# A change to a kernel

A Trainium2 kernel in Tile. Each change is traced through the code before it is run; then its result is given, and at the end why.

## The inputs

The reference program's inputs, by name, type and shape:

~~~text
L0_attn_hidden_states: float32 [1, 2048, 512]
L0_attn_q_w: float32 [512, 512]
L0_attn_q_b: float32 [512]
L0_attn_k_w: float32 [512, 512]
L0_attn_k_b: float32 [512]
L0_attn_v_w: float32 [512, 512]
L0_attn_v_b: float32 [512]
L0_attn_o_w: float32 [512, 512]
L0_attn_o_b: float32 [512]
L0_ffn_sw1: float32 [256, 512]
L0_ffn_swg: float32 [256, 512]
L0_ffn_sw2: float32 [512, 256]
L0_ffn_rw1: float32 [16, 256, 128]
L0_ffn_rwg: float32 [16, 256, 128]
L0_ffn_rw2: float32 [16, 128, 256]
L0_ffn_Wg: float32 [16, 512]
L0_ffn_Wdown: float32 [128, 512]
L0_ffn_Wup: float32 [512, 128]
L0_ffn_biases: float32 [16]
L1_attn_w_qkv: float32 [512, 1536]
L1_attn_w_out: float32 [512, 512]
L1_attn_q_gamma: float32 [32]
L1_attn_k_gamma: float32 [32]
L1_ffn_w_router: float32 [512]
L1_ffn_wq: float32 [512, 2048]
L1_ffn_bq: float32 [2048]
L1_ffn_wk: float32 [512, 1024]
L1_ffn_bk: float32 [1024]
L1_ffn_wv: float32 [512, 1024]
L1_ffn_bv: float32 [1024]
L1_ffn_wo: float32 [2048, 512]
L1_ffn_w_gate: float32 [512, 2048]
L1_ffn_w_up: float32 [512, 2048]
L1_ffn_w_down: float32 [2048, 512]
L1_ffn_ln1_w: float32 [512]
L1_ffn_ln2_w: float32 [512]
~~~

## The kernel

This version passes the check below. Parts that the changes do not touch are left out, as marked.

~~~python
import math
from contextlib import ExitStack
from itertools import chain
import numpy as np
import concourse.bass as bass
import concourse.tile as tile
from concourse import mybir
from concourse._compat import with_exitstack
from concourse.masks import make_block_diagonal, make_identity
F32 = mybir.dt.float32
BF16 = mybir.dt.bfloat16
AF = mybir.ActivationFunctionType
ALU = mybir.AluOpType
AX = mybir.AxisListType
PSUM = bass.MemoryType.PSUM
P = 128
T = 2048
NT = T // P
D = 512
NC = D // P
HEADS, HD = 16, 32
TB = 512
NTB = T // TB
E, TOPK, LAT, HID = 16, 8, 128, 256
WIN = 1024
NWB = WIN // P + 1
K2 = T // 8
NH2, NKV2, HD2 = 16, 8, 128
INTER = 2048
NEG = -1e30
LOW = -3e38
@with_exitstack
def two_layer_kernel(ctx: ExitStack, tc: tile.TileContext, a: dict, out: bass.AP):
    nc = tc.nc
    V, S, G, PE = nc.vector, nc.scalar, nc.gpsimd, nc.tensor
    cpool = ctx.enter_context(tc.tile_pool(name="consts", bufs=1))
    keep = ctx.enter_context(tc.tile_pool(name="keep", bufs=1))
    def const(shape, name, pool=cpool, dtype=F32):
        return pool.tile(shape, dtype, tag=name, name=name)
# ... lines 40 to 55 left out
    def load(eng, dst, src):
        eng.dma_start(out=dst, in_=src)
    def layernorm_stats(pool, dst, src, name):
        st = pool.tile([P, 6], F32, tag="bnst", name=name)
        V.bn_stats(out=st, in_=src)
        V.bn_aggr(out=dst, in_=st)
    def rsqrt_into(dst, var, eps, scale=1.0):
        S.activation(dst, var, AF.Sqrt, bias=eps, scale=scale)
        V.reciprocal(dst, dst)
    def normed(first, xr, pool):
        n = len(xr)
        mean = mv2[:, first : first + n, 0]
        rs = pool.tile([P, 4], F32, tag="rs2", name=f"rs2_{first}")
        sb = pool.tile([P, 2, 4], F32, tag="sb2", name=f"sb2_{first}")
# ... lines 70 to 72 left out
        for i, xt in enumerate(xr):
            t = first + i
            rows = slice(t * P, (t + 1) * P)
            xn = pool.tile([P, D], F32, tag="xn2", name=f"xn2_{t}")
            V.tensor_scalar(xn, xt, mv2[:, t, 0:1], rs[:, i : i + 1], ALU.subtract, ALU.mult)
            load(nc.sync, xn_d[rows, :], xn)
            sj = pool.tile([P, D], F32, tag="sj", name=f"sj_{t}", bufs=1)
# ... lines 80 to 86 left out
    def transpose4(pool, src_of, dst, name, copy, tag="tr"):
        tp = pool.tile([P, NC, P], F32, tag=tag, name=name)
        for c in range(NC):
            PE.transpose(tp[:, c, :], src_of(c), ident)
        copy(dst, tp)
    def vcopy(o, i):
        V.tensor_copy(o, i)
    def scopy(o, i):
        S.copy(o, i)
    wq_in = ExitStack()
    wq_pool = wq_in.enter_context(tc.tile_pool(name="wqp", bufs=1, side="right"))
# ... lines 98 to 100 left out
    with ExitStack() as l0:
        xp = xp_in.enter_context(tc.tile_pool(name="xp", bufs=1, side="right"))
        w0 = l0.enter_context(tc.tile_pool(name="w0", bufs=1))
        def weight(name, shape, src, pool=w0):
            t = const(shape, name, pool)
            load(nc.sync, t, src)
            return t
# ... lines 108 to 113 left out
        with ExitStack() as p1:
            w1 = p1.enter_context(tc.tile_pool(name="w1", bufs=1))
            wk1 = p1.enter_context(tc.tile_pool(name="wk1", bufs=2))
            ps_kv = p1.enter_context(tc.tile_pool(name="ps_kv", bufs=1, space=PSUM))
            ps1 = p1.enter_context(tc.tile_pool(name="ps1", bufs=2, space=PSUM))
            kc = "(c p) o -> p c o"
            x = {}
            def load_x(t):
                x[t] = wk1.tile([P, D], F32, tag="x", name=f"x_{t}", bufs=8)
                load(nc.sync, x[t], a["x"][t * P : (t + 1) * P, :])
# ... lines 124 to 154 left out
            def stats(lo, hi):
                for t in range(lo, hi):
                    layernorm_stats(wk1, mv[:, t, :], x[t], f"st_{t}")
                rsqrt_into(rstd[:, lo:hi], mv[:, lo:hi, 1], eps5)
            stats(0, 1)
            stats(1, 4)
            def gates(b):
                parts = ps1.tile([P, TB], F32, tag="mm", name=f"pgp_{b}")
# ... lines 163 to 167 left out
                gp = wk1.tile([P, TB], F32, tag="gp", name=f"gp_{b}", bufs=1)
                scopy(gp, parts)
                pg = ps1.tile([P, 4, E], F32, tag="tr", name=f"pg_{b}")
# ... lines 171 to 175 left out
            def ranked(b):
# ... lines 177 to 179 left out
                sc = wk1.tile([P, 4, E], F32, tag="sc", name=f"sc_{b}", bufs=1)
                V.tensor_tensor(sc, pr, rb.unsqueeze(1).to_broadcast([P, 4, E]), ALU.add)
                for i in range(4):
                    other = sc[:, i, :].unsqueeze(1).to_broadcast([P, E, E])
                    own = sc[:, i, :].unsqueeze(2).to_broadcast([P, E, E])
                    gt = wk1.tile([P, E, E], F32, tag="gt", name=f"gt_{b}_{i}")
                    eq = wk1.tile([P, E, E], F32, tag="eq", name=f"eq_{b}_{i}")
# ... lines 187 to 191 left out
            gx = [ps_kv.tile([P, D], F32, tag=f"gx{g}", name=f"gx{g}") for g in range(NC)]
            def gathered(t, kk, xn):
                for g in range(NC):
                    PE.matmul(
                        gx[g], kk[:, g * P : (g + 1) * P], xn, start=t == 0, stop=t == NT - 1
                    )
            before = None
            for t in range(NT):
# ... lines 200 to 225 left out
                xn = wk1.tile([P, D], F32, tag="xn", name=f"xn_{t}", bufs=3)
# ... lines 227 to 234 left out
                pk = ps1.tile([P, D], F32, tag="mm", name=f"pk_{t}")
                for c in range(NC):
                    PE.matmul(pk, xt[:, c, :], k_wT[:, c, :], start=c == 0, stop=c == NC - 1)
                kk = wk1.tile([P, D], F32, tag="kk", name=f"kk_{t}")
                V.tensor_tensor(kk, pk, kb, ALU.add)
                ke = wk1.tile([P, D], F32, tag="ke", name=f"ke_{t}")
# ... lines 241 to 244 left out
                if before is not None:
                    gathered(*before)
                before = t, kk, xn
                if t % 4 == 3 and t < NT - 1:
                    gates(t // 4)
                    ranked(t // 4)
            gathered(*before)
            gs = []
            for g in range(NC):
                gs.append(wk1.tile([P, D], F32, tag="gs", name=f"gs_{g}", bufs=4))
                (vcopy if g % 2 else scopy)(gs[g], gx[g])
            gates(NTB - 1)
            def turned_g(g):
                gT = wk1.tile([P, NC, P], F32, tag="ke", name=f"gT_{g}")
                transpose4(
                    ps1, lambda c: gs[g][:, c * P : (c + 1) * P], gT, f"trg_{g}",
                    scopy,
                )
                return gT
            gT = turned_g(0)
            for g in range(NC):
                cols = slice(g * P, (g + 1) * P)
                this, gT = gT, turned_g(g + 1) if g < NC - 1 else None
                kv = ps1.tile([P, P + 1], F32, tag="mm", name=f"kv_{g}")
# ... lines 269 to 273 left out
                ks = wk1.tile([P, 1], F32, tag="ks", name=f"ks_{g}")
# ... lines 275 to 279 left out
        with ExitStack() as p3:
            wk = p3.enter_context(tc.tile_pool(name="wk3", bufs=2, reuse_waits="tile"))
            ps_acc = p3.enter_context(
                tc.tile_pool(name="ps_acc", bufs=1, space=PSUM, reuse_waits="tile")
            )
            ps = p3.enter_context(tc.tile_pool(name="ps3", bufs=7, space=PSUM, reuse_waits="tile"))
            def mm(name):
                return ps.tile([P, TB], F32, tag="mm", name=name)
            def glu(pa, pg, dst, name):
                r = wk.tile([P, TB], F32, tag="r", name=f"r_{name}")
                S.activation(r, pg, AF.Relu)
                S.activation(r, r, AF.Square)
                V.tensor_tensor(dst, pa, r, ALU.mult)
            class Head:
                def __init__(self, b):
                    self.b = b
                    self.atT = wk.tile([P, NC, TB], F32, tag="atT", name=f"atT_{b}")
                    self.sh = wk.tile([P, 2, TB], F32, tag="sh", name=f"sh_{b}")
                def projected(self, g):
# ... lines 299 to 305 left out
                    qe = wk.tile([P, TB], F32, tag="qe", name=f"qe_{b}_{g}")
                    V.tensor_scalar(qe, pq, q_b[:, g : g + 1], 0.0, ALU.add, ALU.min)
                    qr = wk.tile([P, TB], F32, tag="qr", name=f"qr_{b}_{g}")
                    S.activation(qr, pq, AF.Relu, bias=q_b[:, g : g + 1])
# ... lines 310 to 312 left out
                def divided(self, g, qe, qr):
                    b = self.b
                    pz = mm(f"pz_{b}_{g}")
                    PE.matmul(pz, bdz[:, g, :], qe, start=True, stop=True)
                    V.tensor_scalar_add(qr, pz, 1e-6)
                    V.reciprocal(qr, qr)
                    V.tensor_tensor(self.atT[:, g, :], qe, qr, ALU.mult)
                def latent(self):
                    b = self.b
                    pl = mm(f"pl_{b}")
                    for c in range(NC):
                        PE.matmul(
                            pl, WdT[:, c, :], xnT[b][:, c, :], start=c == 0, stop=c == NC - 1
                        )
                    self.xl = wk.tile([P, TB], F32, tag="xl", name=f"xl_{b}")
                    scopy(self.xl, pl)
                def shared(self, j):
                    b = self.b
                    hb = slice(j * P, (j + 1) * P)
                    pa, pg = mm(f"sa_{b}_{j}"), mm(f"sg_{b}_{j}")
                    for wT, pp in ((swgT, pg), (sw1T, pa)):
                        for c in range(NC):
                            PE.matmul(
                                pp, wT[:, c, hb], xnT[b][:, c, :],
                                start=c == 0, stop=c == NC - 1,
                            )
                    glu(pa, pg, self.sh[:, j, :], f"s{b}_{j}")
                def steps(self):
                    last = self.projected(0)
                    yield
                    self.latent()
                    yield
                    for g in range(1, NC):
                        this = self.projected(g)
                        yield
                        self.divided(*last)
                        last = this
                        if g < NC - 1:
                            self.shared(g - 1)
                        yield
                    self.divided(*last)
                    yield
            def expert_weights():
# ... lines 356 to 361 left out
                for q in range(NTB):
# ... lines 363 to 367 left out
                    ws = wk.tile([E, TB], F32, tag="xw", name=f"ws_{q}", bufs=3)
                    scopy(ws, wp)
                    load(nc.sync, w_d[:, q * TB : (q + 1) * TB], ws)
            def folded():
                for g in range(NC):
                    pb = mm(f"pb_{g}")
                    PE.transpose(pb[:, 0:P], bd[:, g, :], ident)
                    scopy(bd[:, g, :], pb[:, 0:P])
                for g in range(NC):
                    pw = mm(f"pw_{g}")
                    PE.matmul(pw, bd[:, g, :], o_wT[:, g, :], start=True, stop=True)
                    scopy(o_wT[:, g, :], pw)
# ... lines 380 to 388 left out
            for b in range(NTB):
# ... lines 390 to 393 left out
                acc = ps_acc.tile([P, TB], F32, tag="acc", name=f"acc_{b}")
                late = []
                def gathered(behind):
                    while len(late) > behind:
                        e, j, h = late.pop(0)
                        PE.matmul(
                            acc, rw2T[:, j, e, :], h,
                            start=e == 0 and j == 0, stop=e == E - 1 and j == 1,
                        )
                for e in range(E):
                    xw = wk.tile([P, TB], F32, tag="xw", name=f"xw_{b}_{e}", bufs=3)
# ... lines 405 to 408 left out
                    for j in range(2):
# ... lines 410 to 414 left out
                        h = wk.tile([P, TB], F32, tag="h", name=f"h_{b}_{e}_{j}", bufs=4)
                        glu(pa, pg, h, f"e{b}_{e}_{j}")
                        late.append((e, j, h))
                        gathered(2)
                    if e >= 4 or b == 0:
                        next(steps, None)
                gathered(0)
                accT = wk.tile([P, TB], F32, tag="accT", name=f"accT_{b}", bufs=1)
                scopy(accT, acc)
                if b == NTB - 1:
                    xp_in.close()
                    def pool(name, bufs):
                        return p4.enter_context(
                            tc.tile_pool(name=name, bufs=bufs, side="right", reuse_waits="tile")
                        )
                    w4, xq, xt4 = pool("w4", 1), pool("xq", 3), pool("xt4", 3)
                    xnq = {}
                    def load_xn(t):
                        xnq[t] = xq.tile([P, D], F32, tag="xn", name=f"xnq_{t}")
                        load(nc.sync, xnq[t], xn_d[t * P : (t + 1) * P, :])
                    def turned(t, pool, tag):
                        xn = xnq.pop(t)
                        if t + 2 < NT:
                            load_xn(t + 2)
                        xnt = xt4.tile([P, NC, P], F32, tag="xnt", name=f"xnt_{t}")
                        transpose4(
                            pool, lambda c: xn[:, c * P : (c + 1) * P], xnt, f"tr2_{t}", scopy, tag
                        )
                        return xnt
# ... lines 444 to 451 left out
                for i in range(TB // P):
                    t = b * (TB // P) + i
                    xr.append(wk.tile([P, D], F32, tag="xr", name=f"xr_{t}", bufs=4))
                    load(nc.sync, xr[i], res_d[t * P : (t + 1) * P, :])
                for i in range(TB // P):
                    t = b * (TB // P) + i
                    tok = slice(i * P, (i + 1) * P)
                    if t == NT - 1:
                        xnt = turned(0, ps, "mm")
                    po = mm(f"po_{b}_{i}")
                    for g in range(NC):
                        PE.matmul(po, atT[:, g, tok], o_wT[:, g, :], start=g == 0, stop=False)
                    for j in range(2):
                        PE.matmul(po, sh[:, j, tok], sw2T[:, j, :], start=False, stop=False)
                    PE.matmul(po, accT[:, tok], WuT, start=False, stop=True)
                    V.tensor_tensor(xr[i], po, xr[i], ALU.add)
                    layernorm_stats(wk, mv2[:, t, :], xr[i], f"st2_{t}")
                    if b == NTB - 1:
# ... lines 470 to 472 left out
    l1 = ctx.enter_context(tc.tile_pool(name="l1", bufs=1, reuse_waits="tile"))
# ... lines 474 to 502 left out
    qkv = ctx.enter_context(tc.tile_pool(name="qkv", bufs=1, reuse_waits="tile"))
# ... lines 504 to 513 left out
    def maxima(i, ps_a):
        nb = min(i + 1, NWB)
        kb0 = i + 1 - nb
        nch = -(-nb // 4)
        mx, nm, pn = mxs[i % 2], nms[i % 2], parts[i % 2]
        for g in range(NC):
            lo = 0
            for c in range(nch):
                w = nb // nch + (c < nb % nch)
                ks = slice((kb0 + lo) * P, (kb0 + lo + w) * P)
                edge = nb == NWB and c == 0
                last = c == nch - 1
                pS = ps_a.tile([P, 4, 4 * P], F32, tag="a", name=f"pa_{i}_{g}_{c}")
                for h in range(4):
                    r = slice(h * HD, (h + 1) * HD)
                    PE.matmul(
                        pS[:, h, : w * P], qT[r, g, i * P : (i + 1) * P], kT[r, g, ks],
                        start=True, stop=not (edge or last),
                    )
                for h in range(4):
                    if edge:
                        PE.matmul(pS[:, h, 0:P], ident_b, mask_b[:, 0, :], start=False, stop=True)
                    if last:
                        PE.matmul(
                            pS[:, h, (w - 1) * P : w * P], ident_b, mask_b[:, 2, :],
# ... lines 539 to 548 left out
        def turn(pool, tag):
            tn = pool.tile([P, NC, P], BF16, tag=tag, name=f"tn_{i}")
            for g in range(NC):
                PE.transpose(tn[:, g, :], pn[:, g].rearrange("p h d -> p (h d)"), ident_b)
            scopy(negT[:, :, i * P : (i + 1) * P], tn)
        yield turn
    class Steps:
        def __init__(self, ps_a):
            self.ps_a, self.pool, self.tag, self.rate = ps_a, None, None, 0.0
            self.steps, self.now, self.owed, self.done, self.turn = iter(()), -1, 0.0, 0, None
        def place(self, pool, tag, rate):
            self.pool, self.tag, self.rate = pool, tag, rate
        def some(self, below=NT, weight=1.0):
            self.owed += self.rate * weight
            while self.owed >= 1.0 - 1e-6:
                if not self.one(below):
                    self.owed = 0.0
                else:
                    self.owed -= 1.0
# ... lines 568 to 583 left out
        def turned(self):
            if self.turn is not None:
                self.turn(self.pool, self.tag)
                self.turn = None
        def rest(self):
            while self.one():
                pass
    def rows_of(j):
        return bass.IndirectOffsetOnAxis(ap=idx[:, j : j + 1], axis=0)
    def gather(dst, src, j):
        G.indirect_dma_start(out=dst, out_offset=None, in_=src[:, :], in_offset=rows_of(j))
    tight = dict(space=PSUM, reuse_waits="tile")
    NSTEPS = sum(NC * -(-min(i + 1, NWB) // 4) for i in range(NT))
    pa_in = ExitStack()
    ps_a = pa_in.enter_context(tc.tile_pool(name="ps_a", bufs=1, **tight))
    early = Steps(ps_a)
    with p4:
        wka, r5, wk = pool("wka", 2), pool("r5", 1), pool("wk4", 2)
        ps = p4.enter_context(tc.tile_pool(name="ps4", bufs=3, **tight))
        ps_t = p4.enter_context(tc.tile_pool(name="ps_t4", bufs=1, **tight))
# ... lines 604 to 606 left out
        HH = HD // 2
# ... lines 608 to 620 left out
        def normed_qk(t, pp):
            qk = wk.tile([P, 2, HEADS, HD], F32, tag="qk", name=f"qk_{t}")
            t1 = wka.tile([P, 2, HEADS, HD], F32, tag="t1", name=f"t1_{t}")
            rr = wka.tile([P, 2, HEADS], F32, tag="rr", name=f"rr_{t}")
# ... lines 625 to 637 left out
            t2 = wka.tile([P, 2, HEADS, HD], F32, tag="t2", name=f"t2_{t}")
# ... lines 639 to 646 left out
        def turned_qk(t, qk, j):
            dst, cp = ((qT, scopy), (kT, vcopy))[j]
            transpose4(
                ps_t, lambda g: qk[:, j, 4 * g : 4 * g + 4, :].rearrange("p h d -> p (h d)"),
                dst[:, :, t * P : (t + 1) * P], f"trqk_{t}_{j}", cp,
            )
        def routing():
# ... lines 654 to 670 left out
            def small(name, n=NT, dtype=F32):
                return const([P, n], name, r5, dtype)
            STEPS = (512, 4, 1)
# ... lines 674 to 692 left out
            def read(src, name):
                dst = wk.tile(src.shape, F32, tag="read", name=name)
                scopy(dst, src)
                return dst
            def largest(m, first, name):
                load(nc.sync, row_d, m)
                row = r5.tile([P, NT * P], F32, tag="row", name=f"row_{name}")
# ... lines 700 to 704 left out
                for k, step in enumerate(STEPS):
                    thr = wk.tile([P, 1], F32, tag="thr", name=f"thr_{name}{k}")
                    V.tensor_tensor(thr, steps[:, k : k + 1], base, ALU.add)
                    ge = r5.tile([P, NT * P], BF16, tag="ge", name=f"ge_{name}{k}")
                    cnt = wk.tile([P, 1], F32, tag="cnt", name=f"cnt_{name}{k}")
# ... lines 710 to 713 left out
                    pc = ps_t.tile([P, 1], F32, tag="tr", name=f"pc_{name}{k}")
# ... lines 715 to 717 left out
                return base
            th = yield from largest(hi, -32768, "h")
            low, above = small("low"), small("above")
            G.tensor_scalar(low, hi, th, None, ALU.is_equal)
            G.tensor_tensor(low, low, lo, ALU.mult)
            G.tensor_scalar(above, hi, th, 1e6, ALU.is_gt, ALU.mult)
            G.tensor_tensor(low, above, low, ALU.add)
            tl = yield from largest(low, 1, "l")
            same, inc, turn = small("same"), small("inc"), small("turn")
            G.tensor_scalar(above, low, tl, None, ALU.is_gt)
            G.tensor_scalar(same, low, tl, None, ALU.is_equal)
            def in_front(which, more, name):
# ... lines 730 to 739 left out
                pl = ps_t.tile([P, NT], F32, tag="tr", name=name)
# ... lines 741 to 750 left out
            while n >= 1:
                G.tensor_tensor(total[:, 0:n], total[:, 0:n], total[:, n : 2 * n], ALU.add)
                n //= 2
            pe = yield from in_front(same, total[:, 0:1], "ties")
            sel = small("sel")
            G.tensor_scalar(sel, pe, K2 - 0.5, None, ALU.is_lt)
            G.tensor_tensor(sel, sel, same, ALU.mult)
            G.tensor_tensor(sel, sel, above, ALU.add)
            pl = yield from in_front(sel, None, "place")
            pos = const([P, NT, 3], "pos", r5)
            G.tensor_scalar_add(pos[:, :, 1], tokc[:, :, 0], float(K2))
# ... lines 762 to 765 left out
            for n in range(4):
                place = wka.tile([P, 2 * HEADS], mybir.dt.int32, tag="rr", name=f"place_{n}")
# ... lines 768 to 774 left out
                for _ in range(4):
                    yield
            while len(gathering) < 1:
                yield
            lists = xt4.tile([P, 4, 2, 2], F32, tag="xnt", name="lists")
# ... lines 780 to 783 left out
            G.tensor_tensor(listed, lists[:, 0], lists[:, 2], ALU.add)
            while len(gathering) < 2:
                yield
            tok = xt4.tile([P, 2], F32, tag="xnt", name="tok")
            G.tensor_copy(tok, listed[:, :, 0])
            G.tensor_copy(idx, tok)
            for j in range(2):
                gather(xs[:, j, :], xn_d, j)
                gather(rope2[:, j, :], a["rope2"], j)
            while len(gathering) < 3:
                yield
            nil = xt4.tile([P, 1], F32, tag="xnt", name="nil")
# ... lines 796 to 801 left out
        for t in range(NT):
            pp = []
            for j in range(3):
                pj = ps.tile([P, D], F32, tag="pj", name=f"p{j}_{t}")
# ... lines 806 to 824 left out
            vt = wk.tile([P, D], F32, tag="vt", name=f"vt_{t}")
# ... lines 826 to 832 left out
        for _ in route:
            pass
    wq_in.close()
    with ExitStack() as p5:
        f5 = p5.enter_context(tc.tile_pool(name="f5", bufs=1, side="right", reuse_waits="tile"))
        fw = p5.enter_context(tc.tile_pool(name="fw", bufs=5, side="right", reuse_waits="tile"))
        wk = p5.enter_context(tc.tile_pool(name="wk6", bufs=2, side="right", reuse_waits="tile"))
        ps = p5.enter_context(tc.tile_pool(name="ps6", bufs=4, **tight))
        late = early
        late.place(ps, "mm", (NSTEPS - late.done) / 182.0)
        def stream(src, name):
            t = fw.tile([P, NC, D], F32, tag="fw", name=name)
            load(nc.sync, t, src.rearrange("(c p) o -> p c o", p=P))
            return t
# ... lines 847 to 852 left out
        def rms_norm_T(src, which, name):
            hT = wk.tile([P, NC, K2], F32, tag="hT", name=f"hT_{name}", bufs=1)
            for j in range(2):
                ss = wk.tile([P, 1], F32, tag="ss", name=f"ss_{name}_{j}")
                h = wk.tile([P, D], F32, tag="qv", name=f"hn_{name}_{j}", bufs=1)
# ... lines 858 to 860 left out
                tp = ps.tile([P, NC, P], F32, tag="mm", name=f"trh_{name}_{j}")
# ... lines 862 to 868 left out
        def project(hT, wt, j, bias, dst, name):
            pj = ps.tile([P, D], F32, tag="mm", name=name)
            for c in range(NC):
                PE.matmul(
                    pj, hT[:, c, j * P : (j + 1) * P], wt[:, c, :], start=c == 0, stop=c == NC - 1
                )
                if c % 2:
                    late.some(weight=1.7)
            V.tensor_tensor(dst, pj, bias, ALU.add)
        hT = rms_norm_T(xs, 0, "a")
        NHC = D // HD2
        HH2 = HD2 // 2
        def rope_project(w_in, b_in, ch, dst, name):
            cs = slice(ch * D, (ch + 1) * D)
            wt = stream(w_in[:, cs], f"{name}w_{ch}")
            bt = wk.tile([P, D], F32, tag="bt", name=f"{name}b_{ch}")
            load(nc.sync, bt, b_in[cs].partition_broadcast(P))
            for j in range(2):
                qv = wk.tile([P, NHC, HD2], F32, tag="qv", name=f"{name}v_{ch}_{j}", bufs=1)
                project(hT, wt, j, bt, qv.rearrange("p h d -> p (h d)"), f"{name}p_{ch}_{j}")
                cos = rope2[:, j, 0:HH2].unsqueeze(1)
                sin = rope2[:, j, HH2:P].unsqueeze(1)
                r1 = wk.tile([P, NHC, HD2], F32, tag="r1", name=f"{name}r1_{ch}_{j}", bufs=2)
                r2 = wk.tile([P, NHC, HD2], F32, tag="r2", name=f"{name}r2_{ch}_{j}", bufs=1)
                half = [P, NHC, HH2]
                lo, hi = slice(0, HH2), slice(HH2, HD2)
                for s in (lo, hi):
                    G.tensor_tensor(r1[:, :, s], qv[:, :, s], cos.to_broadcast(half), ALU.mult)
                G.tensor_tensor(r2[:, :, lo], qv[:, :, hi], sin.to_broadcast(half), ALU.mult)
                G.tensor_tensor(r2[:, :, hi], qv[:, :, lo], sin.to_broadcast(half), ALU.mult)
                G.tensor_tensor(r1[:, :, lo], r1[:, :, lo], r2[:, :, lo], ALU.subtract)
                G.tensor_tensor(r1[:, :, hi], r1[:, :, hi], r2[:, :, hi], ALU.add)
                yield lambda j=j, r1=r1: transpose4(
                    ps, lambda c: r1[:, c, :], dst[:, :, j * P : (j + 1) * P],
                    f"{name}t_{ch}_{j}", scopy, tag="mm",
                )
        turning = []
        def turn():
            if turning:
                turning.pop(0)()
        def rope_projected(*args):
            for later in rope_project(*args):
                turn()
                turning.append(later)
        for ch in range(NKV2 // NHC):
            rope_projected(a["wk"], a["bk"], ch, k2T[:, ch * NHC : (ch + 1) * NHC, :], "k2")
        def values():
            for ch in range(NKV2 * HD2 // D):
                cs = slice(ch * D, (ch + 1) * D)
                wt = stream(a["wv"][:, cs], f"v2w_{ch}")
                bt = wk.tile([P, D], F32, tag="bt", name=f"v2b_{ch}")
                load(nc.sync, bt, a["bv"][cs].partition_broadcast(P))
                for j in range(2):
                    project(hT, wt, j, bt, v2[:, j, cs], f"v2p_{ch}_{j}")
                    turn()
        oT = f5.tile([P, NH2, K2], F32, tag="big", name="oT")
        def queries(ch):
            q2T = wk.tile([P, NHC, K2], F32, tag="q2T", name=f"q2T_{ch}")
            rope_projected(a["wq"], a["bq"], ch, q2T, "q2")
            return q2T
        def attend(ch, q2T):
            rep = NH2 // NKV2
            probs = []
            for j in range(2):
                n = (j + 1) * P
                nm = f"{ch}_{j}"
                pr = wk.tile([P, NHC, K2], F32, tag="pr", name=f"pr_{nm}")
                mx = wk.tile([P, 2, NHC], F32, tag="mx2", name=f"mx2_{nm}")
                for h0 in range(0, NHC, 2):
                    pS = ps.tile([P, 2, K2], F32, tag="mm", name=f"s2_{nm}_{h0}")
                    for hh in range(2):
                        h = h0 + hh
                        PE.matmul(
                            pS[:, hh, :n], q2T[:, h, j * P : (j + 1) * P],
                            k2T[:, (ch * NHC + h) // rep, 0:n], start=True, stop=True,
                        )
                    V.scalar_tensor_tensor(
                        pr[:, h0 : h0 + 2, :n], pS[:, :, :n], 1.0 / math.sqrt(HD2),
                        mask[:, 2 - j : 3, :].rearrange("p b k -> p (b k)").unsqueeze(1)
                        .to_broadcast([P, 2, n]), ALU.mult, ALU.add,
                    )
                late.some(weight=0.9 * (j + 1))
                V.tensor_reduce(mx[:, 0, :], pr[:, :, :n], AX.X, ALU.max, negate=True)
                for hl in range(NHC):
                    S.activation(
                        pr[:, hl, :n], pr[:, hl, :n], AF.Exp, bias=mx[:, 0, hl : hl + 1],
                        accum_out=mx[:, 1, hl : hl + 1],
                    )
                V.reciprocal(mx[:, 1, :], mx[:, 1, :])
                for hl in range(NHC):
                    S.activation(
                        pr[:, hl, :n], pr[:, hl, :n], AF.Copy, scale=mx[:, 1, hl : hl + 1]
                    )
                probs.append(pr)
            yield
            for j in range(2):
                nm = f"{ch}_{j}"
                pT = []
                for b in range(j + 1):
                    pT.append(wk.tile([P, NHC, P], F32, tag="pT", name=f"pT_{nm}_{b}"))
                    transpose4(
                        ps, lambda c: probs[j][:, c, b * P : (b + 1) * P], pT[b],
                        f"trp_{nm}_{b}", scopy, tag="mm",
                    )
                late.some(weight=0.5 * (j + 1))
                po = ps.tile([P, NHC, P], F32, tag="mm", name=f"o2_{nm}")
                for h0 in range(0, NHC, rep):
                    kvh = (ch * NHC + h0) // rep
                    for b in range(j + 1):
                        PE.matmul(
                            po[:, h0 : h0 + rep, :].rearrange("p h q -> p (h q)"),
                            v2[:, b, kvh * HD2 : (kvh + 1) * HD2],
                            pT[b][:, h0 : h0 + rep, :].rearrange("p h q -> p (h q)"),
                            start=b == 0, stop=b == j,
                        )
                late.some(weight=0.9 * (j + 1))
                vcopy(oT[:, ch * NHC : (ch + 1) * NHC, j * P : (j + 1) * P], po)
            yield
        def attended(ch):
            wt = stream(a["wo"][ch * D : (ch + 1) * D, :], f"wo_{ch}")
            for i in range(NC):
                h = ch * NC + i
                for j in range(2):
                    PE.matmul(
                        pa[j], oT[:, h, j * P : (j + 1) * P], wt[:, i, :],
                        start=h == 0, stop=h == NH2 - 1,
                    )
                late.some(weight=1.7)
        waiting = None
        for ch in range(NH2 // NHC):
            q2T = queries(ch)
            if waiting is not None:
                next(waiting)
            else:
                values()
            turn()
            waiting = attend(ch, q2T)
            next(waiting)
        pa = [ps.tile([P, D], F32, tag="mm", name=f"pao_{j}") for j in range(2)]
        for ch in range(NH2 // NHC - 1):
            attended(ch)
        next(waiting)
        attended(NH2 // NHC - 1)
        for j in range(2):
            scopy(delta[:, j, :], pa[j])
            V.tensor_tensor(xs[:, j, :], xs[:, j, :], delta[:, j, :], ALU.add)
        hT = rms_norm_T(xs, 1, "b")
        NFC = INTER // D
        act = f5.tile([P, INTER // P, K2], F32, tag="big", name="act")
        for ch in range(NFC):
            cs = slice(ch * D, (ch + 1) * D)
            wg = stream(a["w_gate"][:, cs], f"wg_{ch}")
            wu = stream(a["w_up"][:, cs], f"wu_{ch}")
            for i in range(NC):
                fs = slice(i * P, (i + 1) * P)
                pg = ps.tile([P, K2], F32, tag="mm", name=f"mg_{ch}_{i}")
                for c in range(NC):
                    PE.matmul(pg, wg[:, c, fs], hT[:, c, :], start=c == 0, stop=c == NC - 1)
                late.some(weight=1.7)
                pu = ps.tile([P, K2], F32, tag="mm", name=f"mu_{ch}_{i}")
                for c in range(NC):
                    PE.matmul(pu, wu[:, c, fs], hT[:, c, :], start=c == 0, stop=c == NC - 1)
                late.some(weight=1.7)
                sg = wk.tile([P, K2], F32, tag="sg", name=f"sg_{ch}_{i}")
                S.activation(sg, pg, AF.Silu)
                V.tensor_tensor(act[:, ch * NC + i, :], pu, sg, ALU.mult)
        pm = [ps.tile([P, D], F32, tag="mm", name=f"pm_{j}") for j in range(2)]
        for ch in range(NFC):
            wd = stream(a["w_down"][ch * D : (ch + 1) * D, :], f"wd_{ch}")
            for i in range(NC):
                f = ch * NC + i
                for j in range(2):
                    PE.matmul(
                        pm[j], act[:, f, j * P : (j + 1) * P], wd[:, i, :],
                        start=f == 0, stop=f == INTER // P - 1,
                    )
                late.some(weight=1.7)
        late.rest()
        gate = wk.tile([P, 2], F32, tag="sg", name="gate")
        S.activation(gate, listed[:, :, 1], AF.Exp, scale=-1.0)
        V.tensor_scalar_add(gate, gate, 1.0)
        V.reciprocal(gate, gate)
        for j in range(2):
            V.tensor_tensor(delta[:, j, :], pm[j], delta[:, j, :], ALU.add)
            V.tensor_scalar_mul(delta[:, j, :], delta[:, j, :], gate[:, j : j + 1])
            G.indirect_dma_start(
                out=res_d[:, :], out_offset=rows_of(j), in_=delta[:, j, :], in_offset=None,
                compute_op=ALU.add,
            )
    pa_in.close()
    vo_pool = ctx.enter_context(
        tc.tile_pool(name="vo_pool", bufs=1, side="right", reuse_waits="tile")
    )
    vs = {}
    for q in (2, 1, 0, 3):
        vs[q] = const([P, 4, D], f"v{q}", vo_pool)
        load(
            nc.sync, vs[q], v_d[4 * q * P : (4 * q + 4) * P, :].rearrange("(t p) d -> p t d", p=P)
        )
    w_out = const([P, NC, D], "w_out", vo_pool)
    load(nc.sync, w_out, a["w_out"].rearrange("(c p) o -> p c o", p=P))
    pt = ctx.enter_context(tc.tile_pool(name="pt", bufs=8, reuse_waits="tile"))
    acc_pool = ctx.enter_context(tc.tile_pool(name="acc_pool", bufs=2, reuse_waits="tile"))
    wk = ctx.enter_context(tc.tile_pool(name="wk7", bufs=2, reuse_waits="tile"))
    ps_s = ctx.enter_context(tc.tile_pool(name="ps_s", bufs=3, **tight))
    ps_v = ctx.enter_context(tc.tile_pool(name="ps_v7", bufs=1, **tight))
    QT = 4
    def units(Q):
        one = [
            (kb, max(QT * Q, kb), min(QT * Q + QT - 1, kb + NWB - 1))
            for kb in range(max(0, QT * Q - NWB + 1), QT * Q + QT)
        ]
        whole = [[u] for u in one if u[2] - u[1] == QT - 1]
        part = [u for u in one if u[2] - u[1] < QT - 1]
        tails = [u for u in part if u[1] == QT * Q]
        heads = {u[1]: u for u in part if u[1] > QT * Q}
        both = [[u, heads.pop(u[2] + 1)] for u in tails]
        whole.sort(key=lambda u: (u[0][0] != QT * Q, u[0][0] + NWB - 1 == u[0][2]))
        return whole + both + [[u] for u in heads.values()]
    def probabilities(g, unit, name, base):
        q0, q1 = unit[0][1] * P, (unit[-1][2] + 1) * P
        n = q1 - q0
        pS = [
            ps_s.tile([P, 2, QT * P], F32, tag="s", name=f"ps_{name}_{hp}") for hp in range(2)
        ]
        for m, (kb, t0, t1) in enumerate(unit):
            for h in range(4):
                r = slice(h * HD, (h + 1) * HD)
                PE.matmul(
                    pS[h // 2][:, h % 2, t0 * P - q0 : (t1 + 1) * P - q0],
                    kT[r, g, kb * P : (kb + 1) * P], qT[r, g, t0 * P : (t1 + 1) * P],
                    start=m == 0, stop=False, skip_group_check=True,
                )
        edge = unit[0][2] == unit[0][0] + NWB - 1
        causal = unit[-1][1] == unit[-1][0]
        spots = []
        if edge and causal and len(unit) == 2:
            spots = [(unit[0][2], 0, 2)]
        else:
            spots += [(unit[0][2], 0, 1)] if edge else []
            spots += [(unit[-1][1], 1, 2)] if causal else []
        for h in range(4):
            r = slice(h * HD, h * HD + 2)
            PE.matmul(
                pS[h // 2][:, h % 2, :n], ones_b[r, :], negT[r, g, q0:q1], start=False,
                stop=not spots, skip_group_check=True,
            )
        for m, (tile_, m0, m1) in enumerate(spots):
            s = slice(tile_ * P - q0, tile_ * P - q0 + (m1 - m0) * P)
            for h in range(4):
                PE.matmul(
                    pS[h // 2][:, h % 2, s], ident_b,
                    maskT_b[:, m0:m1, :].rearrange("p m k -> p (m k)"), start=False,
                    stop=m == len(spots) - 1, skip_group_check=True,
                )
        got = []
        for hp in range(2):
            if base:
                pT = acc_pool.tile([P, 2, QT * P], F32, tag=f"acc{hp}", name=f"acc_{name}_{hp}")
            else:
                pT = pt.tile([P, 2, QT * P], F32, tag="pt", name=f"pt_{name}_{hp}")
            S.activation(pT[:, :, :n], pS[hp][:, :, :n], AF.Exp)
            got.append(pT)
        return got
    def output(i, aT, j0):
        rows = slice(i * P, (i + 1) * P)
        res = wk.tile([P, D], F32, tag="res", name=f"res_{i}")
        load(nc.sync, res, res_d[rows, :])
        po = ps_s.tile([P, D], F32, tag="s", name=f"po_{i}")
        for g in range(NC):
            PE.matmul(
                po, aT[:, g, j0 : j0 + P], w_out[:, g, :], start=g == 0, stop=g == NC - 1
            )
        o = wk.tile([P, D], F32, tag="o", name=f"o_{i}")
        V.tensor_tensor(o, po, res, ALU.add)
        load(nc.sync, out[rows, :], o)
    class Group:
        def __init__(self, Q, g, aT):
            self.Q, self.g, self.aT, self.us = Q, g, aT, units(Q)
            self.av = self.sm = None
            self.acc = []
        def summed(self, n):
            if (self.Q, self.g) == (NT // QT - 1, NC - 1) and n == len(self.us) - 2:
                return True
            return self.Q > 1 and n == len(self.us) - 1
        def values(self, n, got):
            Q, g, unit = self.Q, self.g, self.us[n]
            if n == 0:
                self.av = ps_v.tile([P, QT * P], F32, tag="av", name=f"av_{Q}_{g}")
            q0, o = unit[0][1] * P, QT * Q * P
            for kb, t0, t1 in unit:
                for h in range(4):
                    hs = slice((4 * g + h) * HD, (4 * g + h + 1) * HD)
                    PE.matmul(
                        self.av[h * HD : (h + 1) * HD, t0 * P - o : (t1 + 1) * P - o],
                        vs[kb // 4][:, kb % 4, hs], got[h // 2][:, h % 2, t0 * P - q0 : (t1 + 1) * P - q0],
                        start=n == 0, stop=n == len(self.us) - 1 and kb == unit[-1][0],
                        skip_group_check=True,
                    )
            if n == len(self.us) - 1:
                scopy(self.aT[:, g, :], self.av)
        def sums(self, got, q0, q1, last):
            first = self.sm is None
            if first:
                self.sm = ps_v.tile([P, QT * P], F32, tag="sm", name=f"sm_{self.Q}_{self.g}")
            for h in range(4):
                PE.matmul(
                    self.sm[h * HD : (h + 1) * HD, q0:q1], ones_f,
                    got[h // 2][:, h % 2, : q1 - q0], start=first, stop=last,
                    skip_group_check=True,
                )
        def gathered(self, n, got):
            unit, o = self.us[n], QT * self.Q * P
            q0, q1 = unit[0][1] * P - o, (unit[-1][2] + 1) * P - o
            if n == 0:
                self.acc = got
            elif self.summed(n):
                self.sums(got, q0, q1, False)
            else:
                eng = G if n % 2 else V
                for hp in range(2):
                    part = self.acc[hp][:, :, q0:q1]
                    eng.tensor_tensor(part, part, got[hp][:, :, : q1 - q0], ALU.add)
        def ending(self):
            Q, g, aT = self.Q, self.g, self.aT
            for _ in range(3):
                yield
            self.sums(self.acc, 0, QT * P, True)
            for j in range(QT):
                js = slice(j * P, (j + 1) * P)
                V.reciprocal(self.sm[:, js], self.sm[:, js])
                V.tensor_tensor(aT[:, g, js], aT[:, g, js], self.sm[:, js], ALU.mult)
                if j % 2:
                    yield
            if g == NC - 1:
                for j in range(QT):
                    output(QT * Q + j, aT, j * P)
                    yield
    pending, ending = None, iter(())
    order = [(Q, g) for g in range(NC) for Q in (2, 0)]
    order += [(Q, g) for Q in (1, 3) for g in range(NC)]
    outputs = {}
    for Q, g in order:
        if g == 0:
            outputs[Q] = wk.tile([P, NC, QT * P], F32, tag="aT", name=f"aT_{Q}")
        group = Group(Q, g, outputs[Q])
        for n, unit in enumerate(group.us):
            name = f"{Q}_{g}_{n}"
            got = probabilities(g, unit, name, n == 0)
            if (Q, g, n) == (2, 0, 1):
                early.place(ps_s, "s", 0.0)
                early.turned()
            if pending is not None:
                pending[0].values(*pending[1:])
                pending[0].gathered(*pending[1:])
                if pending[1] == len(pending[0].us) - 1:
                    for _ in ending:
                        pass
                    ending = pending[0].ending()
            next(ending, None)
            pending = (group, n, got)
    group.values(*pending[1:])
    group.gathered(*pending[1:])
    for _ in ending:
        pass
    for _ in group.ending():
        pass
def _rope(n, dim):
    inv = (np.float32(1.0) / np.float32(10000.0) ** (np.arange(0, dim, 2, dtype=np.float32) / np.float32(dim))).astype(np.float32)
    ang = np.arange(n, dtype=np.float32)[:, None] * inv[None, :]
    return np.cos(ang).astype(np.float32), np.sin(ang).astype(np.float32)
def _layouts(inputs):
    g = {k: np.asarray(w) for k, w in inputs.items()}
    a0, f0, a1, f1 = "L0_attn_", "L0_ffn_", "L1_attn_", "L1_ffn_"
    d = {"x": g[a0 + "hidden_states"].reshape(T, D)}
    for n in "qkvo":
        d[n + "_wT"] = g[f"{a0}{n}_w"].T
        d[n + "_b"] = g[f"{a0}{n}_b"]
    d["q_b"] = d["q_b"].reshape(NC, P).T
    d["sw1T"], d["swgT"], d["sw2T"] = (g[f0 + n].T for n in ("sw1", "swg", "sw2"))
    d["rw1T"], d["rwgT"], d["rw2T"] = (g[f0 + n].transpose(2, 0, 1) for n in ("rw1", "rwg", "rw2"))
    d["WgT"], d["WdT"], d["WuT"] = (g[f0 + n].T for n in ("Wg", "Wdown", "Wup"))
    d["rbias"] = g[f0 + "biases"]
    for n in ("w_qkv", "w_out", "q_gamma", "k_gamma"):
        d[n] = g[a1 + n]
    for n in ("w_router", "wq", "bq", "wk", "bk", "wv", "bv", "wo", "w_gate", "w_up", "w_down"):
        d[n] = g[f1 + n]
    for n in ("ln1_w", "ln2_w"):
        d[n] = g[f1 + n].reshape(NC, P).T
    cos, sin = _rope(T, HD)
    d["cos1"] = np.concatenate([cos, cos], 1)
    d["sin1"] = np.concatenate([-sin, sin], 1)
    d["rope2"] = np.concatenate(_rope(T, HD2), 1)
    for n in ("cos1", "sin1"):
        d[n] = d[n].reshape(NT, P, HD).transpose(1, 0, 2)
    return {k: np.ascontiguousarray(w) for k, w in d.items()}
def kernel(**inputs):
    import concourse.bacc as bacc
    from concourse.bass_utils import run_bass_kernel_spmd
    nc = bacc.Bacc("TRN2", target_bir_lowering=False, num_devices=1)
    arrays, aps = {}, {}
    for name, w in _layouts(inputs).items():
        arrays[f"in_{name}"] = w
        aps[name] = nc.dram_tensor(
            f"in_{name}", w.shape, mybir.dt.from_np(w.dtype), kind="ExternalInput"
        ).ap()
    out = nc.dram_tensor("out_0", (T, D), F32, kind="ExternalOutput").ap()
    with tile.TileContext(nc) as tc:
        two_layer_kernel(tc, aps, out)
    r = run_bass_kernel_spmd(nc, [arrays], core_ids=[0])
    return r.results[0]["out_0"].reshape(1, T, D)
~~~

## The check

Each version is built for the chip and then run in the instruction-level simulator with its race detector on. The run must end, and the outputs must be finite and agree with the reference within bounds. A version can fail by a data race, a semaphore race, a deadlock, NaN or inf, wrong values, a read of memory that it has not written, or a refusal by the build. The simulator fills memory that was never written with NaN and refuses most reads of bytes that still belong to an earlier tile. Tile gives a tile its slot at its first write; tiles of one tag take their slots in the order in which the code first writes them, while other ready work may be reordered; a deadlock over slots is found when the kernel is built. The race detector takes semaphore waits and drains, with what follows from them, as order. Queue order serves between TensorE's matmuls and transposes, except in the row-tile case below; on another engine it does not order a compute instruction's write after an earlier compute instruction's read, whatever the distance. It also counts as data races, when nothing orders them, two engines on one PSUM bank and 32-partition quadrant, reads included; two matmuls from different row tiles of one tiling mode into one bank and quadrant; and two Pool instructions in which different Q7 cores both read or both write the same 16 partitions, the cores being counted from each operand's start partition. A wait on an engine's compute instruction covers its earlier compute instructions. Most reads of SBUF or PSUM bytes last written under another tensor's name are refused, padding included.

## Change 1, to the kernel above

~~~diff
--- before.py
+++ after.py
@@ -1130,18 +1130,22 @@
             S.activation(pT[:, :, :n], pS[hp][:, :, :n], AF.Exp)
             got.append(pT)
         return got
-    def output(i, aT, j0):
+    def output(i, aT, j0, pool, tag):
         rows = slice(i * P, (i + 1) * P)
         res = wk.tile([P, D], F32, tag="res", name=f"res_{i}")
         load(nc.sync, res, res_d[rows, :])
-        po = ps_s.tile([P, D], F32, tag="s", name=f"po_{i}")
+        po = pool.tile([P, D], F32, tag=tag, name=f"po_{i}")
         for g in range(NC):
             PE.matmul(
                 po, aT[:, g, j0 : j0 + P], w_out[:, g, :], start=g == 0, stop=g == NC - 1
             )
+            if g == 1:
+                yield
         o = wk.tile([P, D], F32, tag="o", name=f"o_{i}")
         V.tensor_tensor(o, po, res, ALU.add)
         load(nc.sync, out[rows, :], o)
+        yield
+    ready = []
     class Group:
         def __init__(self, Q, g, aT):
             self.Q, self.g, self.aT, self.us = Q, g, aT, units(Q)
@@ -1200,10 +1204,10 @@
                 V.tensor_tensor(aT[:, g, js], aT[:, g, js], self.sm[:, js], ALU.mult)
                 if j % 2:
                     yield
+            for _ in range(min(2, len(ready))):
+                yield from output(*ready.pop(0), ps_v, "sm")
             if g == NC - 1:
-                for j in range(QT):
-                    output(QT * Q + j, aT, j * P)
-                    yield
+                ready.extend((QT * Q + j, aT, j * P) for j in range(QT))
     pending, ending = None, iter(())
     order = [(Q, g) for g in range(NC) for Q in (2, 0)]
     order += [(Q, g) for Q in (1, 3) for g in range(NC)]
@@ -1220,10 +1224,12 @@
                 early.turned()
             if pending is not None:
                 pending[0].values(*pending[1:])
-                pending[0].gathered(*pending[1:])
-                if pending[1] == len(pending[0].us) - 1:
+                last = pending[1] == len(pending[0].us) - 1
+                if last:
                     for _ in ending:
                         pass
+                pending[0].gathered(*pending[1:])
+                if last:
                     ending = pending[0].ending()
             next(ending, None)
             pending = (group, n, got)
@@ -1233,6 +1239,9 @@
         pass
     for _ in group.ending():
         pass
+    for args in ready:
+        for _ in output(*args, ps_s, "s"):
+            pass
 def _rope(n, dim):
     inv = (np.float32(1.0) / np.float32(10000.0) ** (np.arange(0, dim, 2, dtype=np.float32) / np.float32(dim))).astype(np.float32)
     ang = np.arange(n, dtype=np.float32)[:, None] * inv[None, :]
~~~

### Trace

1. The diff, hunk by hunk.
- `output` gains `pool, tag`. Its PSUM tile `po_{i}` comes from that pool, and it becomes a generator with a `yield` after the g == 1 matmul and one at the end.
- `ready = []` is a new Python queue of `(i, aT, j0)`.
- `ending`: after the scaling of `aT`, up to two queued outputs run in `ps_v`, tag `"sm"`. When g == NC - 1 the group's four outputs are queued rather than run.
- Main loop: on a group's last unit the old `ending` is drained before `gathered` instead of after.
- Tail: whatever is left in `ready` runs in `ps_s`, tag `"s"`.
- No shape changes. The pools concerned are `ps_v` (bufs=1), `ps_s` (bufs=3) and, through longer lives, `wk7` tag `"aT"` (bufs=2).

2. Unit counts. With QT=4 and NWB=9:
- Q=2: kb 0..11. Whole for kb 3..8 (6), and three tails each paired with a head, so 9 units.
- Q=3: likewise 9 units.
- Q=1: kb 0..4 whole, heads 5, 6, 7, so 8 units.
- Q=0: kb 0 whole, heads 1, 2, 3, so 4 units.

Group order is (2,0),(0,0),(2,1),(0,1),(2,2),(0,2),(2,3),(0,3),(1,0)..(1,3),(3,0)..(3,3).

3. Calls of an `ending`. It is installed at iteration 0 of the following group, and `next(ending, None)` gives call k at iteration k-1. Calls 1-3 only yield. Call 4 runs `self.sums(self.acc, 0, QT * P, True)` and scales j=0,1. Call 5 scales j=2,3. Calls 6-9 are the two halves of each of two outputs, if any are queued. Call 10 ends it.

4. Does every output run once?
- (2,3).ending has four calls during (0,3) and is drained at iteration 0 of (1,0). `ready` is empty at its `min(2, len(ready))`; it then queues 8..11.
- (0,3).ending, during (1,0), pops 8 and 9, then queues 0..3, leaving [10,11,0,1,2,3].
- (1,0).ending pops 10, 11. (1,1).ending pops 0, 1. (1,2).ending pops 2, 3.
- (1,3).ending pops nothing and queues 4..7. (3,0).ending pops 4, 5; (3,1).ending pops 6, 7.
- (3,2).ending pops nothing. The last `group.ending()` queues 12..15, and the tail loop runs them.

All sixteen rows are written once.

5. Can a half-finished `po` in slot `"sm"` meet a new group's `sm`? For Q > 1, `summed` holds at n = 8, and that `gathered` now follows the drain, so a `po` such as `po_5` in (3,0).ending is finished first. The exception is (3,3), which also sums at n = 7, executed at iteration 8 with no drain. Only eight calls have then been made, so a second output would be half done. Step 4 shows (3,2).ending has no outputs, so it finished at call 6. This closes on the empty queue.

6. Does moving `gathered` past the drain disturb `acc`? The drained ending belongs to the previous group and uses that group's own `self.acc`. `acc0`/`acc1` have two slots. The third base tile comes in `probabilities` at iteration 0 of the group after next, when even the four-unit Q=0 group has given four calls, and call 4 holds the reads of the old `acc`. No new conflict.

7. How long does each `aT` live? The tile comes from `wk.tile([P, NC, QT * P], F32, tag="aT", name=f"aT_{Q}")` with no bufs override, and `wk` is `wk7` with `bufs=2`. First writes are `scopy(self.aT[:, g, :], self.av)` at the last unit of each Q's g=0, in the order aT_2, aT_0, aT_1, aT_3. So aT_1 needs the slot of aT_2 or aT_0.
Before the change, (2,3).ending ran outputs 8..11 itself and was drained at iteration 0 of (1,0), well before aT_1's first write.
After the change, the first write of aT_1 is in `values(7)` of (1,0), executed at iteration 0 of (1,1). By then 8 and 9 are at most issued by (0,3).ending. Outputs 10 and 11 still read aT_2 through `aT[:, g, j0 : j0 + P]`, and they are emitted only in calls 6-9 of (1,0).ending. Outputs 0..3, which read aT_0, come later still. Both slots are therefore held by tiles whose last readers stand later in the code.

8. Can the scheduler run outputs 10 and 11 ahead of the `scopy` into aT_1, since other ready work may be reordered? Their first instruction writes `po_10` in `ps_v` tag `"sm"`, which has one slot. The tile of that tag written before it is `sm_1_0`, first written in call 4 of (1,0).ending (Q=1, so `summed` is false and nothing creates it earlier). First writes within a tag keep code order, so `po_10` needs `sm_1_0` released.
The last readers of `sm_1_0` are `V.tensor_tensor(aT[:, g, js], aT[:, g, js], self.sm[:, js], ALU.mult)` with aT = aT_1. Those read what the `scopy` into aT_1 writes.

9. The chain closes on itself:
- `scopy` to aT_1 waits for the slot of aT_2;
- aT_2 is released only after the matmuls of outputs 10 and 11;
- `po_10` waits for the `"sm"` slot of `sm_1_0`;
- `sm_1_0` is released only after the multiplies on aT_1;
- those need the `scopy` to aT_1.

The alternative slot, aT_0, needs outputs 0..3, whose `po` tiles follow `po_10` in the same one-slot tag. No reordering of ready work breaks the cycle, as none of these instructions is ready. The `"av"` slot jams too: av_1_1 needs av_1_0 released by the same `scopy`.

10. Remaining places. The tail generators use `ps_s` after all scores, with three slots and each output run to its end, so they are sound. `po` is [128, 512] fp32, 2 KiB, which is one bank by the Trainium skill's PSUM page, the same as `sm`, so space does not grow. Within one bank the accumulation of `po` opens with `start=g == 0` after `sm` is released; no second group is open there.

11. Weighing. The outputs and their values are right on paper, and the n = 7 case escapes by the empty queue. The deferred outputs hold both `aT` slots past the first write of aT_1, while the one `"sm"` slot puts those outputs behind work on aT_1. The cycle holds on every schedule that keeps first writes in code order per tag, and is met before any run. The forecast is a slot deadlock found when the kernel is built.

Verdict before the run: it deadlocks (chance of passing: 4 in 100).

### Result

The version deadlocked.

~~~text
DeadlockException: Deadlock detected!
Tile aT_1_8296 (needed by I-8527, InstTensorCopy from kernel.py::95) is waiting for a slot of tag 'aT' of pool 'wk7' (bufs=2); all of that tag's slots are held by aT_0_7140, aT_2_6920.
Tile res_0_8860 (needed by I-8861, InstDMACopy from kernel.py::57) is waiting for a slot of tag 'res' of pool 'wk7' (bufs=2); all of that tag's slots are held by res_10_8651, res_11_8709.
Tile av_1_1_8549 (needed by I-8550, InstMatmult from kernel.py::1166) is waiting for a slot of tag 'av' of pool 'ps_v7' (bufs=1); all of that tag's slots are held by av_1_0_8340.
Tile pt_1_1_5_0_8641 (needed by I-8642, InstActivation from kernel.py::1130) is waiting for a slot of tag 'pt' of pool 'pt' (bufs=8); all of that tag's slots are held by pt_1_1_1_0_8545, pt_1_1_1_1_8547, pt_1_1_2_0_8564, pt_1_1_2_1_8566, pt_1_1_3_0_8584, pt_1_1_3_1_8586, pt_1_1_4_0_8613, pt_1_1_4_1_8615.
Tile po_10_8653 (needed by I-8654, InstMatmult from kernel.py::1139) is waiting for a slot of tag 'sm' of pool 'ps_v7' (bufs=1); all of that tag's slots are held by sm_1_0_8594.
Tile ps_1_1_6_1_8657 (needed by I-8660, InstMatmult from kernel.py::1097) is waiting for a slot of tag 's' of pool 'ps_s' (bufs=3); all of that tag's slots are held by ps_1_1_5_0_8627, ps_1_1_5_1_8628, ps_1_1_6_0_8656.
If the tiles on a line above must be live at the same time, raise bufs= for their tag or give some of them another tag.
  line 1285, in kernel: with tile.TileContext(nc) as tc:
~~~

## Trying a fix

Step 9 found this cycle: aT_1 finds tag 'aT' (bufs=2) held by aT_0 and aT_2, while po_10 waits on sm_1_0 in the one 'sm' slot. Outputs 10 and 11 must precede sm_1_0, so each group-closing ending should queue before it pops.

~~~diff
--- before.py
+++ after.py
@@ -1205,8 +1205,8 @@
                 if j % 2:
                     yield
+            if g == NC - 1:
+                ready.extend((QT * Q + j, aT, j * P) for j in range(QT))
             for _ in range(min(2, len(ready))):
                 yield from output(*ready.pop(0), ps_v, "sm")
-            if g == NC - 1:
-                ready.extend((QT * Q + j, aT, j * P) for j in range(QT))
     pending, ending = None, iter(())
     order = [(Q, g) for g in range(NC) for Q in (2, 0)]
~~~

(2,3) now emits outputs 8 and 9, (0,3) emits 10 and 11 before sm_1_0, so aT_2 frees its slot without aT_1. Outputs 0..3 end under (1,1), before aT_3. Output 11's second half is emitted just after the copy into aT_1, but depends on none of it. Pops for (1,3), (3,0) and (3,3) leave (3,2) empty, so the n = 7 sum stays clear. No space is added; a pass is likely. Chance of passing: 89 in 100.

The patched version passed the check.

The pass confirms that queueing before the pops opens the cycle; the patched version was not run on a chip. "must precede sm_1_0" is too strong, since a third `"aT"` slot would also break the cycle, if space allows. Outputs 2 and 3 are emitted by (1,1)'s ending during group (1,2), with output 3 finished at iteration 0 of (1,3). The patch cures the fault, giving up some delay between scaling and output.

## Why change 1 failed

The deciding rule is Tile's: a tile takes its slot at its first write, first writes of one tag keep code order, and a slot is free only after its holder's last use. The check's notes state the first two, and the deadlock report names the first writes that wait and the tiles that hold their slots. Before the change, the ending of (2,3) ran its own four outputs from `ps_s` and was drained at iteration 0 of (1,0), before the first write of aT_1 at iteration 0 of (1,1).

On a chip. The build stops while the instructions are being ordered, so no program exists and nothing reaches a chip.

The trace in hindsight. The forecast was right. Step 7 decided it, by setting the first write of the third `aT` tile against outputs still to come, and steps 8 and 9 closed the cycle. Recounted: 9, 4, 8 and 9 units for Q = 2, 0, 1, 3; call 4 scales j=0,1; calls 6 to 9 carry two outputs; the queue order in step 4 holds. Step 8 slips once at "Their first instruction writes `po_10`": an output's first instruction is the load into `res`, and the message shows res_10 and res_11 already holding their slots. The cycle is unchanged, because the reads of aT_2 are the matmuls into the `po` tiles. The n = 7 case of step 5 closes on an empty queue, and it still does in the patched version, where outputs 6 and 7 leave in (3,0).ending.

To carry over. When a change defers readers of a rotating tile, count that tag's live tiles at its next first write. Then check whether the deferred readers need a slot of another tag, all of whose slots are held by tiles whose release depends on that very write.
